# A change to a kernel

A Trainium2 kernel in raw Bass. Each change is traced through the code before it is run; then its result is given, and at the end why.

## The inputs

From the reference program:

~~~python
kernel_name = 'mk_adaln_ffn_d1_seqx_r4_78fc6b'
~~~

The reference program's inputs, by name, type and shape:

~~~text
x: float32 [32, 256, 256]
cond_512: float32 [32, 128]
L0_cond_k_aff_w: float32 [256, 128]
L0_cond_k_aff_b: float32 [256]
L0_cond_k_w: float32 [256, 256]
L0_cond_k_b: float32 [256]
L0_cond_o_aff_w: float32 [256, 128]
L0_cond_o_aff_b: float32 [256]
L0_cond_o_w: float32 [256, 256]
L0_cond_o_b: float32 [256]
L0_ffn_router_w: float32 [16, 256]
L0_ffn_gate_up_proj: float32 [16, 256, 512]
L0_ffn_down_proj: float32 [16, 256, 256]
L0_ffn_shared_gate_w: float32 [1024, 256]
L0_ffn_shared_up_w: float32 [1024, 256]
L0_ffn_shared_down_w: float32 [256, 1024]
~~~

## The kernel

This version passes the check below. Parts that the changes do not touch are left out, as marked.

~~~python
from contextlib import ExitStack
import concourse.bass as bass
from concourse import mybir
F32 = mybir.dt.float32
F32R = mybir.dt.float32r
BF16 = mybir.dt.bfloat16
I32 = mybir.dt.int32
ALU = mybir.AluOpType
ACT = mybir.ActivationFunctionType
AX = mybir.AxisListType
P = 128
BATCH, SEQ, F = 32, 256, 256
HEADS, D = 16, 16
EXPERTS, EF = 16, 256
SF = 1024
TOKENS = BATCH * SEQ
KT = F // P
NT = TOKENS // P
BT = SEQ // P
TILES = BT
# ... lines 21 to 23 left out
G = SF // F
JG = JT // G
NMOD = 6
ROUTED = TOKENS // P + EXPERTS - 1
LEAD = 7
SPLITS = 4
UNROLL = 10
# ... lines 31 to 37 stand in the diff
C_ID = 0
C_TRI = C_ID + P
C_PAR = C_TRI + P
C_REV = C_PAR + 2
# ... lines 42 to 55 stand in the diff
            return ctx.enter_context(nc.sbuf_tensor("sb_" + name, shape, dt))
        made = {}
        passed = {nc.sync: "loads_passed", nc.gpsimd: "indirect_passed"}
        def sem(name):
            if name not in made:
                made[name] = ctx.enter_context(nc.semaphore(name))
            return made[name]
        def wait(eng, name, n):
            if not isinstance(n, int) or n > 0:
                eng.wait_ge(sem(name), n)
            if not isinstance(n, int) and eng in passed:
                eng.sem_inc(sem(passed[eng]), 1)
        cst = sb("consts", [P, C_END])
# ... lines 69 to 87 left out
        def part(*shape):
            n = 1
            for m in shape:
                n *= m
            lo = taken[0]
            taken[0] += n
            assert taken[0] <= ARENA
            ap = arena[:, lo:lo + n]
            names = "abc"[:len(shape)]
            if len(shape) > 1:
                ap = ap.rearrange(f"p ({' '.join(names)}) -> p {' '.join(names)}", **dict(zip(names[1:], shape[1:])))
            return ap
        xt = part(KT, SEQ)
        wkb = part(KT, F)
        kq = part(HEADS, BT * D)
        kT = part(PAIRS * HEADS)
        keyT = part(PAIRS, HEADS, BT)
        val2 = part(PAIRS // 2, 2, BT * D)
        sc = part(PAIRS, HEADS)
        probT = part(PAIRS * HEADS)
        ot = part(BT, D, 32)
        aT = part(KT, SEQ)
        demod_b = part(F)
# ... lines 111 to 122 left out
        yT = sb("yT", [P, KT, SEQ])
        y_hi = sb("y_hi", [P, KT, SEQ], F32R)
        y_lo = sb("y_lo", [P, KT, SEQ], F32R)
        silu = sb("silu", [P, 2, F])
        hid = sb("hid", [P, 2, F])
        hid_hi_base = -(-nc.sbuf_base // 32) * 32
        hid_hi = sb("hid_hi", [P, 2, SEQ], F32R)
        hid_lo = sb("hid_lo", [P, 2, SEQ], F32R)
        base = sb("base", [P, BT, F])
        ys = sb("ys", [P, BT, F])
        top = sb("top", [P, TILES])
        expt = sb("expt", [P, TILES])
        ex1 = sb("ex1", [P, TILES])
        score = sb("score", [P, TILES])
        eq = sb("eq", [P, TILES, EXPERTS])
        pick = sb("pick", [P, TILES, EXPERTS])
        pickmax = sb("pickmax", [P, TILES])
        onehot = sb("onehot", [P, TILES, EXPERTS], BF16)
        rank = sb("rank", [P, TILES, EXPERTS])
        slotsel = sb("slotsel", [P, TILES, EXPERTS])
        slotf = sb("slotf", [P, TILES])
        slot = sb("slot", [P, TILES], I32)
        tokid = sb("tokid", [P, TILES], I32)
# ... lines 146 to 149 left out
        tend = sb("tend", [P, EXPERTS])
        before = sb("before", [P, EXPERTS])
        weighed = sb("weighed", [P, EXPERTS])
        which = sb("which", [P, 1])
        first = sb("first", [P, 1])
        within = sb("within", [P, 1])
        starts = sb("starts", [P, 2])
# ... lines 157 to 165 stand in the diff
        gu_hi, gu_lo = (w[:, 0:2, :, :].rearrange("p u k f -> p u (k f)") for w in (gu_hi_w, gu_lo_w))
        res = nc.alloc_sbuf_tensor_at("sb_res", [P, UNROLL, F], F32, offset=down_base)
        bank = [ctx.enter_context(nc.psum_tensor(f"bank{i}", [P, 512], F32)) for i in range(4)]
        ps_o = ctx.enter_context(nc.psum_tensor("bank45", [P, 2 * 512], F32))
        bank += [ps_o[:, 0:512], ps_o[:, 512:1024]]
        bank += [ctx.enter_context(nc.psum_tensor(f"bank{i}", [P, 512], F32)) for i in (6, 7)]
        ps_gu = bank[0:2]
        ps_acc, ps_s, ps_k, ps_t = bank[2], bank[3], bank[6], bank[7]
        HALF = P + EXPERTS
        def rows_of(n):
            return (bank[4] if isinstance(n, int) and n == 0 else ps_s, ps_t)
        def rank_of(f):
            return ps_k if isinstance(f, int) and f == BATCH - 1 else ps_t
        ident = cst[:, C_ID:C_ID + P]
        erev = cst[:, C_REV:C_REV + EXPERTS]
        parity = cst[:, C_PAR:C_PAR + 2]
# ... lines 182 to 186 left out
        def gate_up_of(eng, i):
            at = eng.value_load(woff[0:1, bass.ds(i, 1)], min_val=0, max_val=(EXPERTS - 1) * KT * F)
            return gu_flat[:, bass.ds(at * 2, KT * 2 * EF)]
        @block.sync
        def _(sp):
            sp.dma_start(cst[:, :], consts).then_inc(sem("consts_in"), 16)
# ... lines 193 to 198 left out
            sp.dma_start(bias_k[:, :], k_b.partition_broadcast(P)).then_inc(sem("bias_in"), 16)
            sp.dma_start(xt[:, :, :], xT[0, :, :, :]).then_inc(sem("xt_in"), 16)
            sp.dma_start(turner[:, P:P + KT * EXPERTS].rearrange("p (k o) -> p k o", k=KT),
                         routerT.rearrange("(k p) o -> p k o", p=P)).then_inc(sem("turner_in"), 16)
            for lo in (0, P + KT * EXPERTS):
                sp.dma_start(turner[:, lo:lo + P], consts[:, C_ID:C_ID + P]).then_inc(sem("turner_in"), 16)
            sp.dma_start(whole_gate, sh_gateT.rearrange("(k p) o -> p k o", p=P)).then_inc(sem("shared_in"), 16)
            sp.dma_start(whole_up, sh_upT.rearrange("(k p) o -> p k o", p=P)).then_inc(sem("shared_in"), 16)
            sp.dma_start(whole_down, sh_downT.rearrange("(j p) o -> p j o", p=P)).then_inc(sem("shared_in"), 16)
            sp.wait_ge(sem("fill_ready"), 2)
            fill = ys[:, :, :].rearrange("p t f -> p (t f)").bitcast(I32)
            whole = EXPERTS * TOKENS
# ... lines 211 to 221 stand in the diff
            sp.wait_ge(sem("demod_out"), 16)
            def load_slots(g, u):
                at = sp.value_load(off[0:1, bass.ds(UNROLL * g + u, 1)], min_val=0, max_val=TABLE - P)
                wait(sp, f"res_out{u}", 16 * g)
                sp.dma_start(idx[:, u:u + 1], slot_table[bass.ds(at, P), :]).then_inc(sem(f"idx_in{u}"), 16)
            def load_demod(b):
                if not isinstance(b, int) or b > 1:
                    wait(sp, "wkb_ready", b)
                sp.dma_start(demod_b, demod_rows[bass.ds(b, 1), :].partition_broadcast(P))\
                    .then_inc(sem("demod_in"), 16)
            def load_xt(b):
                wait(sp, "proj_done", b)
                sp.dma_start(xt[:, :, :], xT[bass.ds(b, 1), :, :, :].rearrange("a p k t -> p (a k) t"))\
                    .then_inc(sem("xt_in"), 16)
            def load_base(b):
                wait(sp, "base_out", 16 * b)
                sp.dma_start(base[:, :, :], x[bass.ds(b * BT, BT), :, :].rearrange("t p f -> p t f"))\
# ... lines 239 to 251 stand in the diff
                                 source.rearrange("e (k p) f -> (e k) p f", p=P)[bass.ds(b, 1), :, :]
                                 .rearrange("a p f -> p a f")).then_inc(sem("expert_in"), 16)
            def transfers(b, ahead=True, after=True, last=False):
                if ahead:
                    load_demod(b + 3)
                store_ys(b)
                if ahead:
                    load_xt(b + 3)
                if after:
                    store_base(b - 1)
                if not last:
                    load_base(b)
                    load_experts(b)
            load_demod(1)
            load_xt(1)
            load_demod(2)
            load_xt(2)
            sp.wait_ge(sem("filled"), 80)
            transfers(0, after=False)
            sp.wait_ge(sem("weights_lo"), 3 * SPLITS)
            with sp.Fori(1, BATCH - 3) as b:
                transfers(b)
            for b in range(BATCH - 3, BATCH - 1):
                transfers(b, ahead=False)
            load_experts(BATCH - 1)
            transfers(BATCH - 1, ahead=False, last=True)
            sp.wait_ge(sem("list_ready"), 2)
            sp.wait_ge(sem("slots_out"), 16 * TILES * BATCH)
            for u in range(LEAD):
# ... lines 281 to 283 left out
            for u in range(LEAD, UNROLL):
                load_slots(0, u)
            with sp.Fori(1, BODIES) as g:
                for u in range(UNROLL):
                    load_slots(g, u)
            for u in range(REST):
# ... lines 290 to 298 stand in the diff
                for h, whole in ((0, whole_gate), (1, whole_up)):
                    half = slice(h * F, (h + 1) * F)
                    nc.gpsimd.tensor_tensor(gu_lo_w[:, n, :, half], whole[:, :, n * F:(n + 1) * F],
                                    gu_hi_w[:, n, :, half].bitcast(F32), ALU.subtract)\
                        .then_inc(sem("weights_lo"), 1)
                nc.gpsimd.tensor_tensor(down_lo[:, js, :], whole_down[:, js, :], down_hi[:, js, :].bitcast(F32),
# ... lines 305 to 308 left out
            def scatter_ids(f, paced=True, early=False):
                wait(pool, "slot_ready", f + 1)
                for t in range(TILES):
                    if paced:
                        wait(pool, "hid_ready", JT * f + (3 + t if early else 5 + 2 * t))
                    pool.indirect_dma_start(slot_table[:, :], bass.IndirectOffsetOnAxis(slot[:, t:t + 1], 0),
                                            tokid[:, t:t + 1], None, bounds_check=TABLE - 1, oob_is_err=False)\
                        .then_inc(sem("slots_out"), 16)
            with pool.Fori(0, BATCH - 2) as f:
                scatter_ids(f)
            scatter_ids(BATCH - 2, early=True)
# ... lines 320 to 341 stand in the diff
                if not (last_body and u + LEAD >= REST):
# ... lines 343 to 358 stand in the diff
                for u in range(UNROLL):
                    step(g, u, False)
            for u in range(REST):
                step(last, u, True)
            for u in range(UNROLL):
                pool.wait_ge(sem(f"res_out{u}"), 16 * (last + (u < REST)))
        @block.tensor
        def _(pe):
# ... lines 367 to 383 left out
            mm(ps_t[:, 0:F], ident[0:BATCH, 0:1].to_broadcast([BATCH, P]), dk[:, F:2 * F], start=True, stop=True)\
                .then_inc(sem("demod_spread"), 1)
            def project(m):
# ... lines 387 to 389 left out
                for t in range(BT):
# ... lines 391 to 394 left out
            def gram(m, half):
                if half == 0:
                    wait(pe, "keyT_ready", m + 1)
                    wait(pe, "s_taken", m)
                    wait(pe, "ys_ready", BT * (m - 1))
# ... lines 400 to 408 left out
            def attend(n, half):
                if half == 0:
                    wait(pe, "probT_ready", n + 1)
                    wait(pe, "val_ready", n + 1)
                    wait(pe, "o_taken", BT * n)
                    if isinstance(n, int) and n == 1:
                        wait(pe, "ys_ready", BT)
# ... lines 416 to 423 left out
            def turn(n):
                wait(pe, "o_taken", BT * (n + 1))
                wait(pe, "ys_ready", BT * n)
                wait(pe, "count_ready", n + 1)
                apart = ot[:, :, :, :].rearrange("p t (k d) (h s) -> p t k (d h) s", k=KT, s=BT)
                for k in range(KT):
                    for t in range(BT):
                        lo = k * SEQ + t * P
# ... lines 432 to 434 left out
            def out_linear(n):
                wait(pe, "aT_ready", n + 1)
                for o in range(KT):
                    for k in range(KT):
                        last = mm(ps_t[:, o * SEQ:(o + 1) * SEQ], wo[:, k, o * P:(o + 1) * P], aT[:, k, :],
                                  start=(k == 0), stop=(k == KT - 1))
                last.then_inc(sem("y_done"), 1)
            def route_in(n):
                wait(pe, "yT_ready", n + 1)
                if isinstance(n, int) and n == 0:
                    wait(pe, "o_taken", BT)
                elif not isinstance(n, int) or n + 1 < BATCH:
                    wait(pe, "s_taken", n + 2)
                for t, rows_ in enumerate(rows_of(n)):
                    for k in range(KT):
                        last = mm(rows_[:, k * P:(k + 1) * P + EXPERTS], yT[:, k, t * P:(t + 1) * P],
                                  turner[:, k * HALF:(k + 1) * HALF], start=(k == 0),
                                  stop=(k == KT - 1), skip_group_check=True)
                    last.then_inc(sem("yrow_done"), 1)
            def route_rank(f):
                wait(pe, "onehot_ready", f + 1)
                wait(pe, "k_taken" if isinstance(f, int) and f == BATCH - 1 else "ys_ready",
                     BATCH if isinstance(f, int) and f == BATCH - 1 else BT * (f + 1))
                dest = rank_of(f)
                width = TILES * EXPERTS
                oh = onehot[:, :, :].rearrange("p t e -> p (t e)")
                mm(dest[:, 0:width], tri[:, :], oh, start=True, stop=False, skip_group_check=True)
                for t in range(TILES - 1):
# ... lines 463 to 465 left out
                for t in range(TILES):
                    last = mm(dest[:, width:width + EXPERTS], ones[:, :], oh[:, t * EXPERTS:(t + 1) * EXPERTS],
                              start=False, stop=(t == TILES - 1), skip_group_check=True)
                last.then_inc(sem("rank_done"), 1)
            def shared_in(b, j):
# ... lines 471 to 473 left out
                for h in range(2):
                    lo = h * F + j % JG * P
                    for k in range(KT):
                        for n, (w, a) in enumerate(((gu_hi_w, y_hi), (gu_hi_w, y_lo), (gu_lo_w, y_hi))):
# ... lines 478 to 480 left out
            def shared_out(b, j):
                wait(pe, "hid_lo_ready", JT * b + j + 1)
                if j == 0:
                    wait(pe, "base_ready", b)
                for t in range(BT):
                    for n, (a, w) in enumerate(((hid_hi, down_hi), (hid_hi, down_lo), (hid_lo, down_hi))):
                        last = mm(ps_acc[:, t * F:(t + 1) * F], a[:, j % 2, t * P:(t + 1) * P], w[:, j, :],
                                  start=(j == 0 and t == 0 and n == 0), stop=(j == JT - 1 and t == BT - 1 and n == 2),
                                  skip_group_check=True)
                last.then_inc(sem("down_done"), 1)
# ... lines 491 to 494 left out
            def turn_starts():
                pe.wait_ge(sem("starts_ready"), 2)
                for n in range(2):
                    last = nc.tensor.transpose(ps_k[0:1, n * P:n * P + ROUTED], starts[0:ROUTED, n:n + 1],
                                               ident[0:ROUTED, 0:ROUTED])
                last.then_inc(sem("starts_turned"), 1)
            def first_rows():
                pe.wait_ge(sem("gat_in0"), 16)
                pe.wait_ge(sem("hid_ready"), JT * BATCH - 1)
                for k in range(KT):
                    last = nc.tensor.transpose(bank[0][:, k * P:(k + 1) * P], gat[:, 0, k * P:(k + 1) * P], ident)
                last.then_inc(sem("rx_done"), 1)
            def period(b, after=True, attend_on=True, gram_on=True, project_on=True, early=False, listing=False):
# ... lines 508 to 514 left out
                if after:
                    shared_out(b - 1, 7)
                if attend_on:
# ... lines 518 to 521 left out
                if attend_on:
                    attend(n, 1)
                shared_out(b, 0)
# ... lines 525 to 527 left out
                if early:
                    turn(n)
                shared_out(b, 1)
# ... lines 531 to 533 left out
                if attend_on and not early:
                    turn(n)
                if early:
                    out_linear(n)
                shared_out(b, 2)
                shared_in(b, 5)
                if attend_on and not early:
                    out_linear(n)
                if early:
# ... lines 543 to 559 stand in the diff
            gram(0, 1)
            project(1)
            pe.wait_ge(sem("turner_in"), 48)
            attend(0, 0)
            attend(0, 1)
            gram(1, 0)
            turn(0)
# ... lines 567 to 569 left out
            route_in(0)
# ... lines 571 to 576 left out
            period(BATCH - 2, gram_on=False, project_on=False, early=True)
            period(BATCH - 1, attend_on=False, gram_on=False, project_on=False, listing=True)
            shared_out(BATCH - 1, 7)
# ... lines 580 to 583 left out
            def routed(g, u, first_body, last_body):
                i = UNROLL * g + u
                if not (last_body and u == REST - 1):
                    n = u + 1
                    wait(pe, f"gat_in{n % UNROLL}", 16 * (g + 1 + n // UNROLL))
                    wait(pe, "rx_lo_ready", i)
                    for k in range(KT):
                        last = nc.tensor.transpose(bank[n % 2][:, k * P:(k + 1) * P],
                                                   gat[:, n % UNROLL, k * P:(k + 1) * P], ident)
# ... lines 593 to 598 left out
                for k in range(KT):
                    xk, wk_ = slice(k * P, (k + 1) * P), slice(k * 2 * EF, (k + 1) * 2 * EF)
                    for n, (xs, ws) in enumerate(((rx_hi, gu_hi), (rx_hi, gu_lo), (rx_lo, gu_hi))):
                        last = mm(bank[3 - u % 2][:, :], xs[:, u % 2, xk], ws[:, u % 2, wk_],
# ... lines 603 to 608 left out
            def routed_down(i, u):
                at = pe.value_load(woff[0:1, bass.ds(i, 1)], min_val=0, max_val=(EXPERTS - 1) * KT * F)
                wait(pe, "rhT_ready", i + 1)
                wait(pe, "res_ready", i - 1)
                for k in range(KT):
                    last = mm(bank[4 + u % 2][:, 0:F], rhT[:, u % 2, k * P:(k + 1) * P],
                              dn_flat[:, bass.ds(at + k * F, F)], start=(k == 0), stop=(k == KT - 1))
                last.then_inc(sem("rdown_done"), 1)
            def routed_turn(i, u):
                wait(pe, "rhid_ready", i + 1)
                wait(pe, "rhT_ready", i - 1)
                for k in range(KT):
                    last = nc.tensor.transpose(bank[6 + u % 2][:, k * P:(k + 1) * P],
                                               rhid[:, u % 2, k * P:(k + 1) * P], ident)
                last.then_inc(sem("rh_done"), 1)
            for u in range(UNROLL):
                routed(0, u, True, False)
            with pe.Fori(1, BODIES) as g:
                for u in range(UNROLL):
# ... lines 628 to 630 left out
            routed_down(ROUTED - 2, REST - 2)
            routed_turn(ROUTED - 1, REST - 1)
            routed_down(ROUTED - 1, REST - 1)
        @block.scalar
        def _(act):
# ... lines 636 to 639 left out
            def weight_high(n):
                js = slice(n * JT // SPLITS, (n + 1) * JT // SPLITS)
                for h, whole in ((0, whole_gate), (1, whole_up)):
                    nc.scalar.activation(gu_hi_w[:, n, :, h * F:(h + 1) * F], whole[:, :, n * F:(n + 1) * F],
# ... lines 644 to 653 left out
            def values_apart(m):
                wait(act, "valT_ready", m + 1)
                wait(act, "av_done", 2 * m)
                for s in range(2):
                    ins = nc.scalar.activation(val2[:, :, s, :], valT.rearrange("p (r e) -> p r e", e=BT * D),
# ... lines 659 to 663 left out
            def aT_copy(n):
# ... lines 665 to 667 left out
                for k in range(KT):
                    ins = nc.scalar.activation(aT[:, k, :], ps_t[:, k * SEQ:(k + 1) * SEQ], ACT.Copy,
                                               scale=mod_o[:, k:k + 1])
                ins.then_inc(sem("aT_ready"), 1)
            def yT_copy(n):
                wait(act, "y_done", n + 1)
                wait(act, "y_lo_ready", n)
                wait(act, "yrow_done", BT * n)
                for o in range(KT):
                    ins = nc.scalar.activation(yT[:, o, :], ps_t[:, o * SEQ:(o + 1) * SEQ], ACT.Identity,
# ... lines 678 to 680 left out
            def y_high(n):
                wait(act, "yT_ready", n + 1)
                wait(act, "gu_done", JT * n)
                nc.scalar.activation(y_hi[:, :, :], yT[:, :, :], ACT.Copy).then_inc(sem("y_hi_ready"), 1)
            def score_exp(n):
                wait(act, "top_ready", BT * (n + 1))
# ... lines 687 to 693 stand in the diff
                                         ACT.Copy, scale=score[:, t:t + 1]).then_inc(sem("ys_ready"), 1)
            def silus(b, j):
                wait(act, "gu_done", JT * b + j + 1)
                wait(act, "hid_ready", JT * b + j - 1)
                nc.scalar.activation(silu[:, j % 2, :], ps_gu[j % 2][:, 0:F], ACT.Tanh, scale=0.5)\
                    .then_inc(sem("tanh_ready"), 1)
            def hid_high(b, j):
                wait(act, "hid_ready", JT * b + j + 1)
                wait(act, "down_done", JT * b + j - 1)
                nc.scalar.activation(hid_hi[:, j % 2, :], hid[:, j % 2, :], ACT.Copy).then_inc(sem("hid_hi_ready"), 1)
# ... lines 704 to 707 left out
            def period(b, after=True, attend_on=True, gram_on=True, early=False, routed_next=False):
# ... lines 709 to 722 left out
                if early:
# ... lines 724 to 726 left out
                if early:
                    yT_copy(n)
                if attend_on and not early:
# ... lines 730 to 732 left out
                if attend_on and not early:
# ... lines 734 to 740 left out
                    act.wait_ge(sem("gu_done"), JT * b + 4)
                    gu_high(0, 0, gate_up_of(act, 0))
                silus(b, 6)
                hid_high(b, 6)
                if routed_next:
                    gu_high(1, 1, gate_up_of(act, 1))
# ... lines 747 to 754 stand in the diff
            weight_high(0)
            weight_high(1)
            exps(0)
            weight_high(2)
            weight_high(3)
            keys_apart(1)
            aT_copy(0)
            yT_copy(0)
            y_high(0)
            values_apart(1)
            score_exp(0)
            exps(1)
            act.wait_ge(sem("filled"), 80)
            period(0, after=False)
            with act.Fori(1, BATCH - 3) as b:
                period(b)
            period(BATCH - 3)
            period(BATCH - 2, gram_on=False, early=True)
            period(BATCH - 1, attend_on=False, gram_on=False, routed_next=True)
            silus(BATCH - 1, 7)
            hid_high(BATCH - 1, 7)
            def rx_high(i, u):
                wait(act, "rx_done", i + 1)
                wait(act, "rgu_done", i - 1)
                nc.scalar.activation(rx_hi[:, u % 2, :], bank[u % 2][:, 0:KT * P], ACT.Copy)\
                    .then_inc(sem("rx_hi_ready"), 1)
            def routed(g, u, first_body, last_body):
                i = UNROLL * g + u
# ... lines 783 to 789 left out
                nc.scalar.activation(rsilu[:, u % 2, :], bank[3 - u % 2][:, 0:EF], ACT.Silu)\
# ... lines 791 to 795 left out
            def rhT_copy(i, u):
                wait(act, "rh_done", i + 1)
                wait(act, "rdown_done", i - 1)
                nc.scalar.activation(rhT[:, u % 2, :], bank[6 + u % 2][:, 0:KT * P], ACT.Copy)\
                    .then_inc(sem("rhT_ready"), 1)
            rx_high(0, 0)
            for u in range(UNROLL):
                routed(0, u, True, False)
            with act.Fori(1, BODIES) as g:
                for u in range(UNROLL):
# ... lines 806 to 808 left out
            rhT_copy(ROUTED - 1, REST - 1)
        @block.vector
        def _(dve):
            v = nc.vector
            dve.wait_ge(sem("consts_in"), 16)
            v.tensor_copy(tri[:, :], cst[:, C_TRI:C_TRI + P]).then_inc(sem("tri_ready"), 1)
            v.tensor_copy(count[:, :], cst[:, C_BASE:C_BASE + EXPERTS]).then_inc(sem("count_ready"), 1)
            v.tensor_copy(tokid[:, :], cst[:, C_TOK:C_TOK + TILES]).then_inc(sem("tokid_ready"), 1)
            dve.wait_ge(sem("style_done"), 1)
            dve.wait_ge(sem("bias_in"), 32)
            for w in range(2 * KT):
                v.tensor_scalar(mods[:, :, w], ps_k[:, w * BATCH:(w + 1) * BATCH], biases[:, w:w + 1], None, ALU.add)\
                    .then_inc(sem("styles_ready"), 1)
            dve.wait_ge(sem("styles_ready"), 2 * KT)
            for w in range(2 * KT):
                v.tensor_tensor(sq[:, w, :], mods[:, :, w], mods[:, :, w], ALU.mult)\
# ... lines 825 to 827 left out
            for n, wt in enumerate((wk[:, :, :], wo[:, :, :])):
                flat = wt.rearrange("p k o -> p (k o)")
                v.tensor_tensor(squares[:, n, :], flat, flat, ALU.mult).then_inc(sem("squares_ready"), 1)
# ... lines 831 to 833 left out
            v.tensor_scalar(dk[:, 0:F], ps_s[0:BATCH, 0:F], EPS, None, ALU.add).then_inc(sem("sumsq_eps"), 1)
            dve.wait_ge(sem("sumsq_done"), 2)
            v.tensor_scalar(do_, ps_o[:, 0:KT * BATCH], EPS, None, ALU.add).then_inc(sem("sumsq_eps"), 1)
            def newton(name, ready, total, root, t, dest):
# ... lines 838 to 842 left out
                v.tensor_tensor(b, a, a, ALU.mult).then_inc(sem(name), 1)
                dve.wait_ge(sem(name), 2)
                v.tensor_tensor(b, b, total, ALU.mult).then_inc(sem(name), 1)
                dve.wait_ge(sem(name), 3)
                v.tensor_scalar(b, b, -0.5, 1.5, ALU.mult, ALU.add).then_inc(sem(name), 1)
                dve.wait_ge(sem(name), 4)
                return v.tensor_tensor(dest, a, b, ALU.mult)
            newton("newton_k", "sqrt_k", dk[:, 0:F], dk[:, F:2 * F], newton_k, dk[:, F:2 * F])\
                .then_inc(sem("demod_k"), 1)
            def weigh_keys(spread):
                for k in range(KT):
                    ins = v.scalar_tensor_tensor(wkb[:, k, :], wk[:, k, :], mod_k[:, k:k + 1], spread,
                                                 ALU.mult, ALU.mult)
# ... lines 856 to 867 left out
            def keys_next(b):
                wait(dve, "wkb_ready", b)
                v.tensor_copy(mod_k[:, :], mods[:, bass.ds(b, 1), 0:KT].rearrange("p b w -> p (b w)"))\
# ... lines 871 to 875 left out
            def mod_out(n):
                wait(dve, "yT_ready", n)
                v.tensor_copy(mod_o[:, :], mods[:, bass.ds(n, 1), KT:NMOD].rearrange("p b w -> p (b w)"))\
                    .then_inc(sem("mod_o_ready"), 1)
            def keys(m):
                wait(dve, "proj_done", m + 1)
                wait(dve, "val_ready", m)
                v.tensor_tensor(kq[:, :, :].rearrange("p h (s d) -> p s h d", s=BT),
                                ps_k[:, :].rearrange("p (s h d) -> p s h d", s=BT, h=HEADS),
                                bias_k[:, :].rearrange("p (h d) -> p h d", h=HEADS).unsqueeze(1)
                                .to_broadcast([P, BT, HEADS, D]), ALU.add).then_inc(sem("k_taken"), 1)
# ... lines 887 to 894 left out
            def soft(m):
# ... lines 896 to 900 left out
                v.tensor_tensor(sc[:, :, :], scores, rowmax[:, :].unsqueeze(2).to_broadcast([P, PAIRS, HEADS]),
                                ALU.subtract).then_inc(sem("s_taken"), 1)
            def soft_scale(n):
                wait(dve, "exp_ready", n + 1)
                v.tensor_reduce(z[:, :], sc[:, :, :], AX.X, ALU.add).then_inc(sem("z_ready"), 1)
# ... lines 906 to 908 left out
                v.tensor_tensor(sc[:, :, :], sc[:, :, :], rz[:, :].unsqueeze(2).to_broadcast([P, PAIRS, HEADS]),
                                ALU.mult).then_inc(sem("prob_ready"), 1)
# ... lines 911 to 915 left out
            def values_turn(n, t):
# ... lines 917 to 919 left out
                v.transpose(ot[:, t, :, :], ps_o[:, :].rearrange("p (r s d) -> p s d r", s=BT, d=D)[:, t, :, :])\
                    .then_inc(sem("o_taken"), 1)
            def y_low(n):
                wait(dve, "y_hi_ready", n + 1)
                v.tensor_tensor(y_lo[:, :, :], yT[:, :, :], y_hi[:, :, :].bitcast(F32), ALU.subtract)\
                    .then_inc(sem("y_lo_ready"), 1)
            def hidden(b, j):
                wait(dve, "tanh_ready", JT * b + j + 1)
                v.scalar_tensor_tensor(silu[:, j % 2, :], silu[:, j % 2, :], 1.0, ps_gu[j % 2][:, 0:F],
                                       ALU.add, ALU.mult).then_inc(sem("silu_ready"), 1)
                wait(dve, "silu_ready", JT * b + j + 1)
                wait(dve, "hid_lo_ready", JT * b + j - 1)
                v.scalar_tensor_tensor(hid[:, j % 2, :], ps_gu[j % 2][:, F:2 * F], 0.5, silu[:, j % 2, :],
                                       ALU.mult, ALU.mult)\
                    .then_inc(sem("hid_ready"), 1)
            def hid_low(b, j):
                wait(dve, "hid_hi_ready", JT * b + j + 1)
                v.tensor_tensor(hid_lo[:, j % 2, :], hid[:, j % 2, :], hid_hi[:, j % 2, :].bitcast(F32), ALU.subtract)\
                    .then_inc(sem("hid_lo_ready"), 1)
            def per_tile(a):
                return a.unsqueeze(2).to_broadcast([P, TILES, EXPERTS])
            def per_expert(a):
                return a.unsqueeze(1).to_broadcast([P, TILES, EXPERTS])
            def highest(n):
                for t, rows_ in enumerate(rows_of(n)):
                    wait(dve, "yrow_done", BT * n + t + 1)
                    logits = rows_[:, P:HALF]
                    v.tensor_reduce(top[:, t:t + 1], logits, AX.X, ALU.max).then_inc(sem("top_ready"), 1)
                    wait(dve, "top_ready", BT * n + t + 1)
                    v.tensor_scalar(eq[:, t, :], logits, top[:, t:t + 1], None, ALU.is_equal)\
                        .then_inc(sem("eq_ready"), 1)
            def score_of(n):
                wait(dve, "expt_ready", n + 1)
                v.tensor_scalar(ex1[:, :], expt[:, :], 1.0, None, ALU.add).then_inc(sem("ex1_ready"), 1)
                wait(dve, "ex1_ready", n + 1)
                v.reciprocal(score[:, :], ex1[:, :]).then_inc(sem("score_ready"), 1)
            def next_ids(f):
                wait(dve, "slots_out", 16 * TILES * f)
                wait(dve, "tokid_ready", f)
                v.tensor_scalar(tokid[:, :], tokid[:, :], float(SEQ), None, ALU.add)\
                    .then_inc(sem("tokid_ready"), 1)
            def choose(f):
                wait(dve, "eq_ready", TILES * (f + 1))
                wait(dve, "slot_ready", f)
                v.tensor_tensor(pick[:, :, :], eq[:, :, :], per_expert(erev), ALU.mult).then_inc(sem("pick_ready"), 1)
# ... lines 965 to 969 left out
            def place(f):
                width = TILES * EXPERTS
                wait(dve, "rank_done", f + 1)
                wait(dve, "count_ready", f + 1)
                v.tensor_tensor(rank[:, :, :], rank_of(f)[:, 0:width].rearrange("p (t e) -> p t e", e=EXPERTS),
                                per_expert(count[:, :]), ALU.add).then_inc(sem("rank_ready"), 1)
                wait(dve, "rank_ready", f + 1)
                v.tensor_tensor(count[:, :], count[:, :], rank_of(f)[:, width:width + EXPERTS], ALU.add)\
                    .then_inc(sem("count_ready"), 1)
                wait(dve, "count_ready", f + 2)
                v.tensor_tensor(slotsel[:, :, :], rank[:, :, :], onehot[:, :, :], ALU.mult)\
                    .then_inc(sem("rank_taken"), 1)
                wait(dve, "rank_taken", f + 1)
                v.tensor_reduce(slotf[:, :], slotsel[:, :, :], AX.X, ALU.add).then_inc(sem("slotf_ready"), 1)
# ... lines 984 to 986 left out
            def sum_rows(b):
                wait(dve, "down_done", JT * (b + 1))
                wait(dve, "residual_in", 16 * (b + 1))
                v.tensor_tensor(base[:, :, :], ps_acc[:, :].rearrange("p (t f) -> p t f", t=BT), base[:, :, :],
                                ALU.add).then_inc(sem("base_ready"), 1)
# ... lines 992 to 996 left out
            tile = cst[:, C_TOK:C_TOK + 1]
            def list_tiles(j):
                if j == 1:
                    dve.wait_ge(sem("count_ready"), BATCH + 1)
                    link(v.tensor_tensor(held[:, :], count[:, :], cst[:, C_BASE:C_BASE + EXPERTS], ALU.subtract))
                    v.tensor_scalar(more[:, :], held[:, :], cst[:, C_STEP:C_STEP + 1], None, ALU.is_gt)\
                        .then_inc(sem("more_ready"), 1)
                if j == 2:
# ... lines 1005 to 1007 left out
                    link(v.tensor_tensor_scan(tend[:, :], held[:, :], ntile[:, :], 0.0, ALU.mult, ALU.add))
                    link(v.tensor_scalar(before[:, :], tend[:, :], tile, None, ALU.is_le))
                    link(v.tensor_reduce(which[:, :], before[:, :], AX.X, ALU.add))
                    link(v.tensor_tensor(weighed[:, :], before[:, :], ntile[:, :], ALU.mult))
                    link(v.tensor_reduce(first[:, :], weighed[:, :], AX.X, ALU.add))
                    link(v.tensor_tensor(within[:, :], tile, first[:, :], ALU.subtract))
                    link(v.tensor_scalar(within[:, :], within[:, :], float(P), None, ALU.mult))
                    v.scalar_tensor_tensor(starts[:, 0:1], which[:, :], float(TOKENS), within[:, :], ALU.mult, ALU.add)\
                        .then_inc(sem("starts_ready"), 1)
                    v.tensor_scalar(starts[:, 1:2], which[:, :], float(EXPERTS - 1), float(KT * F), ALU.min, ALU.mult)\
                        .then_inc(sem("starts_ready"), 1)
                if j == 3:
                    dve.wait_ge(sem("starts_turned"), 1)
                    v.tensor_copy(off[:, :], ps_k[0:1, 0:ROUTED]).then_inc(sem("list_ready"), 1)
                    v.tensor_copy(woff[:, :], ps_k[0:1, P:P + ROUTED]).then_inc(sem("list_ready"), 1)
# ... lines 1023 to 1026 left out
            def period(b, after=True, attend_on=True, gram_on=True, project_on=True, early=False, listing=False):
                n, m = b + 1, b + 2
                if attend_on:
# ... lines 1030 to 1032 left out
                if attend_on:
# ... lines 1034 to 1050 left out
                if attend_on:
# ... lines 1052 to 1054 left out
                else:
                    if not isinstance(b, int) or b > 0:
# ... lines 1057 to 1060 left out
                if attend_on:
                    values_turn(n, 0)
                if early:
# ... lines 1064 to 1066 left out
                if attend_on and not early:
# ... lines 1068 to 1079 left out
                if early:
# ... lines 1081 to 1083 left out
                if listing:
                    dve.wait_ge(sem("expert_in"), EXPERTS_IN)
                    gu_low(0, 0, gate_up_of(dve, 0))
                hid_low(b, 6)
                if early:
                    next_ids(n)
                    place(n)
# ... lines 1091 to 1099 stand in the diff
            keys_next(1)
            soft(0)
            soft_scale(0)
            soft_turn(0)
            keys(1)
            keys_turn(1)
            mod_out(0)
            values_turn(0, 0)
            values_turn(0, 1)
            keys_next(2)
            values(1)
            highest(0)
            y_low(0)
            choose(0)
            soft(1)
            dve.wait_ge(sem("filled"), 80)
            period(0, after=False)
            with dve.Fori(1, BATCH - 3) as b:
                period(b)
            period(BATCH - 3, project_on=False)
            period(BATCH - 2, gram_on=False, project_on=False, early=True)
            period(BATCH - 1, attend_on=False, gram_on=False, project_on=False, listing=True)
            hidden(BATCH - 1, 7)
            hid_low(BATCH - 1, 7)
            sum_rows(BATCH - 1)
            def rx_low(i, u):
                wait(dve, "rx_hi_ready", i + 1)
                v.tensor_tensor(rx_lo[:, u % 2, :], bank[u % 2][:, 0:KT * P], rx_hi[:, u % 2, :].bitcast(F32),
                                ALU.subtract).then_inc(sem("rx_lo_ready"), 1)
            def rhidden(g, u, first_body, last_body):
                i = UNROLL * g + u
# ... lines 1131 to 1136 left out
                wait(dve, "rsilu_ready", i + 1)
                wait(dve, "rh_done", i - 1)
                v.tensor_tensor(rhid[:, u % 2, :], bank[3 - u % 2][:, EF:2 * EF], rsilu[:, u % 2, :], ALU.mult)\
                    .then_inc(sem("rhid_ready"), 1)
                if not (first_body and u < 2):
                    result(i - 2, u - 2, g if u >= 2 else g - 1)
                if ahead:
# ... lines 1144 to 1153 stand in the diff
            for u in range(UNROLL):
                rhidden(0, u, True, False)
            with dve.Fori(1, BODIES) as g:
                for u in range(UNROLL):
                    rhidden(g, u, False, False)
            for u in range(REST):
                rhidden(BODIES, u, False, True)
            for u in (REST - 2, REST - 1):
                result(BODIES * UNROLL + u, u, BODIES)
NAMES = ["xT", "x", "condT", "k_affT", "k_wT", "k_b", "o_affT", "o_wT", "bias_cols", "routerT",
         "gate_up", "down", "sh_gateT", "sh_upT", "sh_downT", "consts"]
def constants(np):
    c = np.zeros((P, C_END), np.float32)
    i = np.arange(P)
    c[:, C_ID:C_ID + P] = np.eye(P)
    c[:, C_TRI:C_TRI + P] = i[:, None] < i[None, :]
    c[:, C_PAR:C_PAR + 2] = i[:, None] // D % 2 == np.arange(2)[None, :]
# ... lines 1171 to 1176 stand in the diff
           L0_cond_o_aff_b, L0_cond_o_w, L0_cond_o_b, L0_ffn_router_w, L0_ffn_gate_up_proj, L0_ffn_down_proj,
           L0_ffn_shared_gate_w, L0_ffn_shared_up_w, L0_ffn_shared_down_w):
    import numpy as np
    import concourse.bacc as bacc
    from concourse.bass_utils import run_bass_kernel_spmd
    flat = np.ascontiguousarray(x).reshape(TOKENS, F)
    by_dim = np.arange(F).reshape(HEADS, D).T.reshape(F)
    data = dict(
        xT=flat.reshape(BATCH, SEQ, KT, P).transpose(0, 3, 2, 1),
        x=flat.reshape(TOKENS // P, P, F),
# ... lines 1187 to 1189 left out
        bias_cols=np.stack([np.asarray(b).reshape(KT, P).T
                            for b in (L0_cond_k_aff_b, np.asarray(L0_cond_o_aff_b)[by_dim], L0_cond_o_b)], axis=1).reshape(P, 3 * KT),
        routerT=np.asarray(L0_ffn_router_w).T, gate_up=L0_ffn_gate_up_proj, down=L0_ffn_down_proj,
        sh_gateT=np.asarray(L0_ffn_shared_gate_w).T, sh_upT=np.asarray(L0_ffn_shared_up_w).T,
        sh_downT=np.asarray(L0_ffn_shared_down_w).T, consts=constants(np),
    )
    nc = bacc.Bacc("TRN2", target_bir_lowering=False, num_devices=1)
    arrays, args = {}, []
    for name in NAMES:
# ... lines 1199 to 1205 stand in the diff
~~~

## The check

Each version is built for the chip and then run in the instruction-level simulator with its race detector on. The run must end, and the outputs must be finite and agree with the reference within bounds. A version can fail by a data race, a semaphore race, a deadlock, NaN or inf, wrong values, a read of memory that it has not written, or a refusal by the build. The simulator fills memory that was never written with NaN and refuses most reads of bytes that still belong to an earlier tile.

## Change 1, to the kernel above

~~~diff
--- before.py
+++ after.py
@@ -31,7 +31,6 @@
 BODIES = ROUTED // UNROLL
 REST = ROUTED - BODIES * UNROLL
 TABLE = EXPERTS * TOKENS + ROUTED * P
-EMPTY = TOKENS
 EXPERTS_IN = 16 * 2 * BATCH
 EPS = 1e-8
 SCALE = 1.0 / D ** 0.5
@@ -42,14 +41,14 @@
 C_BASE = C_REV + EXPERTS
 C_STEP = C_BASE + EXPERTS
 C_TOK = C_STEP + 1
-C_END = C_TOK + TILES
+C_EMPTY = C_TOK + TILES
+C_END = C_EMPTY + P
 ARENA = 27 * F
 def build_program(nc, xT, x, condT, k_affT, k_wT, k_b, o_affT, o_wT, bias_cols, routerT,
                   gate_up, down, sh_gateT, sh_upT, sh_downT, consts, out):
     demod_rows = nc.dram_tensor("demod_rows", [BATCH, F], F32).ap()
     slot_table = nc.dram_tensor("slot_table", [TABLE, 1], I32).ap()
-    y_rows = nc.dram_tensor("y_rows", [TOKENS + 1, F], F32).ap()
-    rows = nc.dram_tensor("routed_rows", [TOKENS + 1, 2 * F], F32).ap()
+    y_rows = nc.dram_tensor("y_rows", [TOKENS + P, F], F32).ap()
     ctx = ExitStack()
     with ctx:
         def sb(name, shape, dt=F32):
@@ -157,9 +156,8 @@
         off = sb("off", [1, ROUTED], I32)
         woff = sb("woff", [1, ROUTED], I32)
         idx = sb("idx", [P, UNROLL], I32)
-        idx_half = sb("idx_half", [P, LEAD], I32)
         taken[0] = 0
-        gat = part(UNROLL, 2 * F)
+        gat = part(UNROLL, F)
         rsilu, rhid = silu, hid
         rhT = nc.alloc_sbuf_tensor_at("sb_rhT", [P, 2, KT * P], F32, offset=hid_hi_base)
         rx_hi, rx_lo = (w[:, :, :] for w in (y_hi, y_lo))
@@ -211,11 +209,10 @@
             for n in range(2):
                 sp.dma_start(slot_table[n * whole // 2:(n + 1) * whole // 2, :].rearrange("(p t) o -> p (t o)", p=P),
                              fill).then_inc(sem("filled"), 16)
-            sp.dma_start(slot_table[whole:TABLE, :].rearrange("(p t) o -> p (t o)", p=P), fill[:, 0:ROUTED])\
+            sp.dma_start(slot_table[whole:TABLE, :].rearrange("(p t) o -> p (t o)", t=P), fill[0:ROUTED, 0:P])\
                 .then_inc(sem("filled"), 16)
-            sp.dma_start(rows[TOKENS:TOKENS + 1, :], base[0:1, :, :].rearrange("p t f -> p (t f)"))\
-                .then_inc(sem("filled"), 16)
-            sp.dma_start(y_rows[TOKENS:TOKENS + 1, :], base[0:1, 0, :]).then_inc(sem("filled"), 16)
+            sp.dma_start(out[TOKENS:TOKENS + P, :], base[:, 0, :]).then_inc(sem("filled"), 16)
+            sp.dma_start(y_rows[TOKENS:TOKENS + P, :], base[:, 0, :]).then_inc(sem("filled"), 16)
             sp.wait_ge(sem("demod_k"), 1)
             sp.dma_start(demod_rows, dk[:, F:2 * F])\
                 .then_inc(sem("demod_out"), 16)
@@ -239,13 +236,12 @@
                     .then_inc(sem("residual_in"), 16)
             def store_base(b):
                 wait(sp, "base_ready", b + 1)
-                sp.dma_start(rows[bass.ds(b * SEQ, SEQ), F:2 * F].rearrange("(t p) f -> p t f", p=P),
+                sp.dma_start(out[bass.ds(b * SEQ, SEQ), :].rearrange("(t p) f -> p t f", p=P),
                              base[:, :, :]).then_inc(sem("base_out"), 16)
             def store_ys(b):
                 wait(sp, "ys_ready", BT * (b + 1))
-                for table in (rows[bass.ds(b * SEQ, SEQ), 0:F], y_rows[bass.ds(b * SEQ, SEQ), :]):
-                    sp.dma_start(table.rearrange("(t p) f -> p t f", p=P), ys[:, :, :])\
-                        .then_inc(sem("ys_out"), 16)
+                sp.dma_start(y_rows[bass.ds(b * SEQ, SEQ), :].rearrange("(t p) f -> p t f", p=P), ys[:, :, :])\
+                    .then_inc(sem("ys_out"), 16)
             def load_experts(b):
                 for dest, source in ((e_gu, gate_up), (e_down, down)):
                     sp.dma_start(dest[:, :, :, :].rearrange("p e k f -> p (e k) f")[:, bass.ds(b, 1), :],
@@ -290,9 +286,12 @@
                 load_slots(BODIES, u)
         @block.gpsimd
         def _(pool):
-            pool.memset(ys[:, :, :].rearrange("p t f -> p (t f)").bitcast(I32), EMPTY).then_inc(sem("fill_ready"), 1)
-            pool.memset(base[0:1, :, :], 0.0).then_inc(sem("fill_ready"), 1)
+            pool.memset(base[:, 0, :], 0.0).then_inc(sem("fill_ready"), 1)
             pool.memset(ones[:, :], 1.0).then_inc(sem("ones_ready"), 1)
+            pool.wait_ge(sem("consts_in"), 16)
+            nc.gpsimd.tensor_copy(ys[:, :, :].rearrange("p t (n l) -> p (t n) l", l=P).bitcast(I32),
+                                  cst[:, C_EMPTY:C_EMPTY + P].unsqueeze(1).to_broadcast([P, BT * F // P, P]))\
+                .then_inc(sem("fill_ready"), 1)
             def weight_low(n):
                 pool.wait_ge(sem("weights_hi"), 3 * (n + 1))
                 js = slice(n * JT // SPLITS, (n + 1) * JT // SPLITS)
@@ -320,22 +319,13 @@
             scatter_ids(BATCH - 1, paced=False)
             def gather(g, u):
                 wait(pool, f"idx_in{u}", 16 * (g + 1))
-                pool.indirect_dma_start(gat[:, u, :], None, rows[:, :],
-                                        bass.IndirectOffsetOnAxis(idx[:, u:u + 1], 0), bounds_check=TOKENS, oob_is_err=False)\
+                pool.indirect_dma_start(gat[:, u, :], None, y_rows[:, :],
+                                        bass.IndirectOffsetOnAxis(idx[:, u:u + 1], 0), bounds_check=TOKENS + P - 1, oob_is_err=False)\
                     .then_inc(sem(f"gat_in{u}"), 16)
-            def gather_first(u):
-                pool.indirect_dma_start(gat[:, u, 0:F], None, y_rows[:, :],
-                                        bass.IndirectOffsetOnAxis(idx[:, u:u + 1], 0), bounds_check=TOKENS,
-                                        oob_is_err=False).then_inc(sem(f"gat_in{u}"), 16)
-            def gather_second(u):
-                pool.indirect_dma_start(gat[:, u, F:2 * F], None, rows.rearrange("r (h f) -> (r h) f", h=2),
-                                        bass.IndirectOffsetOnAxis(idx_half[:, u:u + 1], 0),
-                                        bounds_check=2 * TOKENS + 1, oob_is_err=False)\
-                    .then_inc(sem(f"late_in{u}"), 16)
             def scatter(g, u):
                 wait(pool, "res_ready", g * UNROLL + u + 1)
                 pool.indirect_dma_start(out, bass.IndirectOffsetOnAxis(idx[:, u:u + 1], 0),
-                                        res[:, u, :], None, bounds_check=TOKENS - 1, oob_is_err=False)\
+                                        res[:, u, :], None, bounds_check=TOKENS + P - 1, oob_is_err=True, compute_op=ALU.add)\
                     .then_inc(sem(f"res_out{u}"), 16)
             last = BODIES
             def step(g, u, last_body):
@@ -343,16 +333,10 @@
                     gather(g + (u + LEAD) // UNROLL, (u + LEAD) % UNROLL)
                 scatter(g, u)
             pool.wait_ge(sem("filled"), 80)
-            pool.wait_ge(sem("ys_out"), 32 * BATCH)
+            pool.wait_ge(sem("ys_out"), 16 * BATCH)
             for u in range(LEAD):
-                pool.wait_ge(sem(f"idx_in{u}"), 16)
-                gather_first(u)
-            nc.gpsimd.tensor_scalar(idx_half[:, :], idx[:, 0:LEAD], 2, 1, ALU.mult, ALU.add)\
-                .then_inc(sem("halves_ready"), 1)
-            pool.wait_ge(sem("halves_ready"), 1)
+                gather(0, u)
             pool.wait_ge(sem("base_out"), 16 * BATCH)
-            for u in range(LEAD):
-                gather_second(u)
             for u in range(UNROLL):
                 step(0, u, False)
             with pool.Fori(1, last) as g:
@@ -543,17 +527,17 @@
                     route_in(n)
                 shared_out(b, 3)
                 shared_in(b, 6)
+                if attend_on and not early:
+                    route_in(n)
                 shared_out(b, 4)
                 shared_in(b, 7)
                 if early:
                     route_rank(b + 1)
                 if listing:
                     first_rows()
-                if attend_on and not early:
-                    route_in(n)
+                shared_out(b, 5)
                 if project_on:
                     project(m + 1)
-                shared_out(b, 5)
                 shared_out(b, 6)
             project(0)
             gram(0, 0)
@@ -687,7 +671,7 @@
                 nc.scalar.activation(expt[:, :], top[:, :], ACT.Exp, scale=-1.0).then_inc(sem("expt_ready"), 1)
             def ys_copy(n):
                 wait(act, "score_ready", n + 1)
-                wait(act, "ys_out", 32 * n)
+                wait(act, "ys_out", 16 * n)
                 for t, rows_ in enumerate(rows_of(n)):
                     nc.scalar.activation(ys[:, t, :].rearrange("p (k f) -> p k f", k=KT),
                                          rows_[:, 0:2 * HALF].rearrange("p (k c) -> p k c", k=KT)[:, :, 0:P],
@@ -747,8 +731,8 @@
                 if gram_on:
                     exps(m)
                 if attend_on:
+                    score_exp(n)
                     y_high(n)
-                    score_exp(n)
             keys_apart(0)
             values_apart(0)
             act.wait_ge(sem("shared_in"), 48)
@@ -1091,9 +1075,9 @@
                     list_tiles(1)
                     y_low(n)
                 elif attend_on:
-                    y_low(n)
                     highest(n)
                     choose(n)
+                    y_low(n)
             keys(0)
             keys_turn(0)
             values(0)
@@ -1144,10 +1128,8 @@
                     gu_low(i + 2, u + 2, weights)
             def result(i, u, g):
                 wait(dve, "rdown_done", i + 1)
-                if isinstance(i, int) and i < LEAD:
-                    dve.wait_ge(sem(f"late_in{u}"), 16)
                 wait(dve, f"res_out{u % UNROLL}", 16 * g)
-                v.tensor_tensor(res[:, u % UNROLL, :], bank[4 + u % 2][:, 0:F], gat[:, u % UNROLL, F:2 * F], ALU.add)\
+                v.tensor_copy(res[:, u % UNROLL, :], bank[4 + u % 2][:, 0:F])\
                     .then_inc(sem("res_ready"), 1)
             rx_low(0, 0)
             gu_low(1, 1, gate_up_of(dve, 1))
@@ -1171,6 +1153,7 @@
     c[:, C_REV:C_REV + EXPERTS] = EXPERTS - np.arange(EXPERTS)
     c[:, C_BASE:C_BASE + EXPERTS] = TOKENS * np.arange(EXPERTS)
     c[:, C_STEP] = P * i
+    c[:, C_EMPTY:C_EMPTY + P] = TOKENS + i[None, :]
     c[:, C_TOK:C_TOK + TILES] = i[:, None] + P * np.arange(TILES)[None, :]
     return c
 def kernel(x, cond_512, L0_cond_k_aff_w, L0_cond_k_aff_b, L0_cond_k_w, L0_cond_k_b, L0_cond_o_aff_w,
@@ -1199,7 +1182,7 @@
         a = np.ascontiguousarray(data[name])
         arrays["in_" + name] = a
         args.append(nc.dram_tensor("in_" + name, a.shape, mybir.dt.from_np(a.dtype), kind="ExternalInput").ap())
-    out = nc.dram_tensor("out_rows", (TOKENS, F), F32, kind="ExternalOutput").ap()
+    out = nc.dram_tensor("out_rows", (TOKENS + P, F), F32, kind="ExternalOutput").ap()
     build_program(nc, *args, out)
     r = run_bass_kernel_spmd(nc, [arrays], core_ids=[0])
-    return r.results[0]["out_rows"].reshape(BATCH, SEQ, F)
+    return r.results[0]["out_rows"][0:TOKENS].reshape(BATCH, SEQ, F)
~~~

### Trace

1. The hunks, in order.
- Constants: EMPTY goes. C_EMPTY adds P columns to `consts`, and C_END grows by 128.
- DRAM: `routed_rows` goes, `y_rows` becomes TOKENS+P rows, and `out` also becomes TOKENS+P rows.
- SBUF: `idx_half` goes and `gat` halves to [P, 10, 256].
- Sync fills: the tail of `slot_table` is filled with `t=P`, and `out` and `y_rows` tails are filled from `base[:, 0, :]`.
- `store_base` writes `out`. `store_ys` is one DMA, so `ys_out` rises by 16 per batch.
- Pool: `base[:, 0, :]` memset, a copy of cst to ys, one gather form, and a scatter with `compute_op=ALU.add`. The `late_in` and `halves_ready` semaphores go.
- PE period: `route_in` moves before `shared_out(b, 4)`, and `shared_out(b, 5)` moves before `project`.
- Scalar: `ys_copy` waits 16*n, and `score_exp` runs before `y_high`.
- Vector: `highest`, `choose`, then `y_low`. `result` becomes a copy.
- Host: the C_EMPTY values and the cut of the output.

2. Constants. C_EMPTY = C_TOK+TILES, so the TOK columns (2) and the EMPTY columns (128) do not overlap. The host writes `TOKENS + i[None, :]`, 8192 to 8319, which is exact in fp32. SBUF grows by 512 bytes a partition against 28 bytes freed. `gat` lies in the fixed arena and shrinks, so no space sum is needed for it.

3. The fill. The view `p t (n l) -> p (t n) l` with F=256 and l=128 gives [128, 4, 128], and the source broadcast is [P, BT*F//P = 4, P]. The shapes agree. Both operands are in SBUF on GpSimd, and fp32 to int32 converts whole numbers. Who writes cst first? `pool.wait_ge(sem("consts_in"), 16)` closes that. `fill_ready` gets one from the memset and one from the copy, and sync waits for 2, the total, so neither increment can stand in for the other.

4. Table contents. Each half is 65536 entries = 128 × 512. Entry p*512+t gets 8192 + t%128, so a block of 128 aligned slots holds 128 different dummy rows. ROUTED = 64+15 = 79. The tail is 79*128 entries, viewed as [79, 128] from `fill[0:79, 0:128]`, which agrees. Starts are which*8192 + 128*k, always aligned. `filled` counts 2+1+1+1 = 5 DMAs = 80, matching every wait of 80.

5. First reads of DRAM. `y_rows` tail rows are zeroed before `filled` reaches 80, and pool waits 80. Rows 0 to 8191 come from `store_ys`, and pool waits `16 * BATCH` = 512 with 32 DMAs of 16. The `out` rows are written by `store_base`, and pool waits `base_out` 512 before any `step`. The accumulate therefore reads written bytes. `base` and `ys` are overwritten only after `filled` 80, waited by sync before `transfers(0)` and by scalar before `period(0)`.

6. `ys_copy(n)` waits 16*n: for n=1 that is the single store of batch 0, and for n=31 it is 496. Does an early increment of a later store fill the count? The store of n needs `ys_ready` 2(n+1), which `ys_copy(n)` itself makes, so no later store is in flight.

7. Gather and its slots. gat[:, u, :] is [P, 256] from `y_rows` rows of 256, with bound 8319 and largest index 8319. Tile 10 uses slot 0: step i=3 gathers it after `idx_in0` 32, which follows `load_slots(1, 0)` waiting `res_out0` 16, the completion of scatter 0. Scatter 0 follows the transposes of slot 0 through rx, rgu, rdown and `res_ready`. The reuse is ordered. The earliest gathers overlay old arena buffers, but they fall after all `ys_out`; the region is smaller than the old one.

8. `result(i)`: rdown_done i+1, `res_out` 16*g, then a PSUM to SBUF `tensor_copy` [P, 256], which is legal on the vector engine. No read of `gat`'s second half remains in the printed code, and no printed wait on `late_in` or `halves_ready` remains.

9. The arithmetic. `out` gets base, then scatter adds the routed row once for its token, as each token has one slot. Dummy lanes gather zeros and add zero, and the host cuts `[0:TOKENS]`. Accumulating on the GpSimd queue is the legal place for it. `oob_is_err=True` cannot fire, the largest index being 8319.

10. Question: do two scatters touch one row? Real tokens do not repeat. Dummy lane l of any two partly empty tiles names row 8192+l, and tiles past the last expert are all dummy. Scatter i waits only `res_ready` i+1, and `result(i)` waits only for scatter i-10, so up to ten scatters may be in flight. The Trainium skill's DMA page says that nothing holds the bytes between an accumulate's read and write, and one queue does not order two DMAs. On the chip an addition may be lost, but the addends and the starting value are zero, and these rows are cut away. The value is safe. Whether the race detector objects depends on how it treats indirect row addresses on one queue, which the code does not show. It remains an open risk.

11. Moved `route_in(n)`. It waits `yT_ready` n+1 and `s_taken` n+2. Could `soft(m)` sit behind something that needs `shared_out(b, 4)`? `hid_high(b, 6)` waits `down_done` JT*b+5, which is shared_out(b, 4), so `hid_low(b, 6)` does too. After `hid_low(b, 6)` the vector period has only place, `list_tiles(1)`, highest, choose and y_low, so soft is before it. Hidden(b, 6) needs gu_done of `shared_in(b, 6)`, issued before route_in. hid_low(b, 5) needs shared_out(b, 3), also before. Soft's exact line is left out, yet no cycle appears.

12. New order on scalar and vector. `highest(n)` needs `yrow_done`; `score_exp(n)` needs `top_ready`; `y_high(n)` needs gu_done JT*n, from shared_in(b, 7), which follows route_in; `y_low(n)` needs y_hi. The chain is PE, vector, scalar, vector, with no back edge. In the early period the highest call is left out, but place(n) needs its onehot and comes before y_low. `shared_out(b, 5)` before `project` removes a delay and adds no wait.

13. PSUM. `route_in` writes ps_t after `yT_ready` says scalar has read it, and ps_s after s_taken. Project still writes ps_k under its own waits. No bank loses a guard.

14. Weighing. Values, counts, shapes and first reads close. The riskiest access is the accumulate scatter on the shared dummy rows; values are closed by the zero fill and by `[0:TOKENS]`, while a race report on DRAM stays possible. The passing kernel too leaves several scatters into `out` in flight, though on disjoint rows, so it does not settle that case. The forecast is a pass by a small margin, with a data race as the alternative.

Verdict before the run: it passes the check (chance of passing: 60 in 100).

### Result

The version failed with a data race.

~~~text
RaceCondition: Single-core race (core 0)
READ(out_rows) without proper synchronization with prior op WRITE(out_rows) that updates res_out5 to 16, but this READ only waited on res_out5 >= 0. Both are SDMA packets (numbered per (queue, engine) ring, over the whole run, in the order their producers registered them): prior is packet #82 on SWDGE queue 0 (qPoolDynamic) engine 11; current is packet #84 on SWDGE queue 0 (qPoolDynamic) engine 11: same ring (engine 11), but no packet from #82 up to (not including) #84 carries DMB, and a bit on the later packet itself orders nothing before it. Remedy: DMB on the earlier packet (or one between  [cut]
Prior Instruction I-792 :  PL DMACopy out=[dt.float32@out_rows_set:[[256, 8320], [1, 256]]] in=[dt.float32@sb_res_50_set+1280:[[2560, 128], [1, 256]], dt.int32@sb_idx_set+5:[[10, 128], [1, 1]], R[Pool_val_8319_790]] queue=qPoolDynamic mode=Copy oob_is_err=True cce_op=AluOpType.add single_packet=False ant_dge_precooked=False  update:S[res_out5]+=16
Current Instruction I-800 :  PL DMACopy out=[dt.float32@out_rows_set:[[256, 8320], [1, 256]]] in=[dt.float32@sb_res_50_set+1536:[[2560, 128], [1, 256]], dt.int32@sb_idx_set+6:[[10, 128], [1, 1]], R[Pool_val_8319_798]] queue=qPoolDynamic mode=Copy oob_is_err=True cce_op=AluOpType.add single_packet=False ant_dge_precooked=False  update:S[res_out6]+=16
~~~

## Trying a fix

Step 10 found this: `res_out5` and `res_out6` are two accumulate scatters, and the later READ of `out_rows` waits for 0, with both packets on engine 11. The repair must supply the earlier scatter's completion; waiting in `scatter` covers first body, loop and rest. The message is cut.

~~~diff
--- before.py
+++ after.py
@@ -325,4 +325,5 @@
             def scatter(g, u):
                 wait(pool, "res_ready", g * UNROLL + u + 1)
+                wait(pool, f"res_out{(u - 1) % UNROLL}", 16 * (g + 1) if u > 0 else 16 * g)
                 pool.indirect_dma_start(out, bass.IndirectOffsetOnAxis(idx[:, u:u + 1], 0),
                                         res[:, u, :], None, bounds_check=TOKENS + P - 1, oob_is_err=True, compute_op=ALU.add)\
~~~

Scatter i now starts only after all 16 increments of scatter i-1, so the whole chain into `out` is ordered. For u = 0 the predecessor is `res_out9` of the previous body, count 16*g; the first scatter skips the wait. The next increment of each counted semaphore is issued after its wait, and the DMA waited for is already issued, so no cycle arises. The helper also adds to `indirect_passed`, a small risk. A fault hidden until now remains possible. Chance of passing: 85 in 100.

The patched version passed the check.

The run confirms that waiting for the previous scatter cures the fault for the check; it was not run on a chip. No printed line waits on `indirect_passed`, so the small risk named there rested on lines left out. The patch adds more order than needed: tiles with disjoint rows also wait, which gives up all overlap between scatters. "The repair must supply the earlier scatter's completion" is too strong: spare rows of its own for each tile, or the old bound `TOKENS - 1` with `oob_is_err=False`, would remove the shared rows.

## Why change 1 failed

The DMA page has an accumulate wait for the semaphore of any earlier DMA on the same bytes. Before change 1 the scatter was a plain write, and empty slots held `EMPTY`, which the bound `TOKENS - 1` dropped, so no two scatters wrote one row. After it, the empty lanes of different tiles share rows, and even on one ring a read after an earlier write is not ordered. A chip's returned values would not suffer: the shared rows start at zero, receive zeros and are cut by `[0:TOKENS]` (not run).

On a chip. Only the checker objects to this; by the code and the pages no harm to the result on a chip follows (not run).

The trace in hindsight. Step 10's "up to ten scatters" holds only at the end, where the last tiles have no `gather` ahead of them. Before that, the wait that step 7 itself traced (`idx_in` after `res_out`) keeps at most three in flight, which still left neighbours unordered until the patched version. Step 10 then left the verdict to how the detector treats "indirect row addresses on one queue", and step 14 forecast a pass because the values were safe. Harmless values were allowed to outweigh an overlap already found, though the check lists a data race as a failure by itself.

The printed code sufficed to call the risk: `C_EMPTY` repeats one set of 128 rows in every block, the new bound admits them, and `wait(pool, "res_ready", g * UNROLL + u + 1)` was the only wait inside `scatter`.

Step 11's list of what follows `hid_low(b, 6)` on the vector engine misses `next_ids`, which does not move `soft`. These counts recheck: `filled` 80, `ys_out` 512, 79 tail blocks.

To carry over. When a plain write becomes an accumulate, or padding lanes of a scatter become in-range rows, check that no other DMA in flight touches the same rows without an order between them: the DMA page has an accumulate wait for the earlier DMA's semaphore, and zero addends do not satisfy the race check.
